# A change to a kernel

A Trainium2 kernel in raw Bass. Each change is traced through the code before it is run; then its result is given, and at the end why.

## The inputs

From the reference program:

~~~python
kernel_name = 'mk_prb_d4_jaxref_r8_e1c631'
~~~

The reference program's inputs, by name, type and shape:

~~~text
L0_attn_x: float32 [16, 256, 128]
L0_attn_w_q: float32 [16, 64, 128]
L0_attn_w_k: float32 [16, 64, 128]
L0_attn_w_v: float32 [16, 64, 128]
L0_attn_w_o: float32 [128, 1024]
L0_ffn_gate_w: float32 [128, 8]
L0_ffn_gate_b: float32 [8]
L0_ffn_w1: float32 [8, 128, 512]
L0_ffn_b1: float32 [8, 512]
L0_ffn_w2: float32 [8, 512, 128]
L0_ffn_b2: float32 [8, 128]
L1_attn_W_qkv: float32 [128, 384]
L1_attn_b_qkv: float32 [384]
L1_ffn_Wqkv: float32 [6, 128, 3072]
L1_ffn_q_scale: float32 [6, 64]
L1_ffn_k_scale: float32 [6, 64]
L1_ffn_Wo: float32 [6, 1024, 128]
L1_ffn_ln_g: float32 [6, 128]
L1_ffn_ln_b: float32 [6, 128]
L1_ffn_W1: float32 [6, 128, 682]
L1_ffn_b1: float32 [6, 682]
L1_ffn_W2: float32 [6, 341, 128]
L1_ffn_b2: float32 [6, 128]
L2_attn_Wq: float32 [128, 128]
L2_attn_bq: float32 [128]
L2_attn_Aq: float32 [8, 128]
L2_attn_Bq: float32 [128, 8]
L2_attn_Wk: float32 [128, 128]
L2_attn_bk: float32 [128]
L2_attn_Ak: float32 [8, 128]
L2_attn_Bk: float32 [128, 8]
L2_attn_Wv: float32 [128, 128]
L2_attn_bv: float32 [128]
L2_attn_Av: float32 [8, 128]
L2_attn_Bv: float32 [128, 8]
L2_attn_Wo: float32 [128, 128]
L2_attn_bo: float32 [128]
L2_attn_Ao: float32 [8, 128]
L2_attn_Bo: float32 [128, 8]
L2_ffn_w1: float32 [512, 128]
L2_ffn_b1: float32 [512]
L2_ffn_w2: float32 [128, 512]
L2_ffn_b2: float32 [128]
L3_attn_W_in: float32 [128, 384]
L3_attn_b_in: float32 [384]
L3_attn_W_out: float32 [128, 128]
L3_attn_b_out: float32 [128]
L3_attn_gamma: float32 [128]
L3_attn_beta: float32 [128]
L3_ffn_gate_w: float32 [8, 128]
L3_ffn_gate_proj_w: float32 [8, 256, 128]
L3_ffn_up_proj_w: float32 [8, 256, 128]
L3_ffn_down_proj_w: float32 [8, 128, 256]
~~~

## The kernel

This version passes the check below. Parts that the changes do not touch are left out, as marked.

~~~python
from contextlib import ExitStack
import numpy as np
import concourse.bass as bass
from concourse import mybir
F32 = mybir.dt.float32
BF16 = mybir.dt.bfloat16
ACT = mybir.ActivationFunctionType
ALU = mybir.AluOpType
X_AXIS = mybir.AxisListType.X
XY_AXIS = mybir.AxisListType.XY
D = 128
SEQ = 256
TOK = 16 * SEQ
GT = 512
NG = TOK // GT
NT = TOK // 128
HEADS = 16
# ... lines 18 to 21 left out
START = 1
# ... lines 23 to 36 left out
    def sb(self, name, shape, dt=F32):
        return self.ctx.enter_context(self.nc.sbuf_tensor(f"{self.name}_{name}", shape, dt))
    def ps(self, name, shape, dt=F32):
        return self.ctx.enter_context(self.nc.psum_tensor(f"{self.name}_{name}_ps", shape, dt))
    def sems(self, names):
        new = [self.nc.alloc_semaphore(f"{self.name}_{n}") for n in names.split()]
        self.semaphores += new
        return new
# ... lines 45 to 51 left out
        raw = s.sb("raw", [128, IN["c_bf"].shape[1]])
# ... lines 53 to 66 left out
            ve.tensor_copy(R["head_ones"][:, :], raw[:, raw.shape[1] - 128:]).then_inc(cast, 1)
            ve.wait_ge(cast, START + 4)
def norm_stage(nc, R, name, again=False):
# ... lines 70 to 102 left out
def attn8_stage(nc, R, name, W, scale, affine=False, rope=False, project=False, residual=False):
    R8 = 32
    with Stage(nc, name) as s:
        xs = s.sb("xs", [128, GT])
        wq, wk = s.sb("wq", [128, 4, 128]), s.sb("wk", [128, 4, 128])
        wv, vb = s.sb("wv", [128, D]), s.sb("vb", [128, D])
        qkb, low = s.sb("qkb", [128, 8]), s.sb("low", [128, 2])
        full = s.sb("full", [128, 2, GT])
# ... lines 111 to 134 stand in the diff
            yt = s.sb("yt", [128, GT])
# ... lines 136 to 155 left out
        ident = R["ident"]
        identb = R["ident_bf"]
# ... lines 158 to 164 stand in the diff
                sp.dma_start(dst[:, :, :], src).then_inc(loaded, 16)
            sp.dma_start(wv[:, :], W["wv"]).then_inc(loaded, 16)
            sp.dma_start(vb[:, :], W["vb"].broadcast_to([128, D])).then_inc(loaded, 16)
# ... lines 168 to 189 left out
        def _(pe):
# ... lines 191 to 198 left out
            def scores(g, u):
                b, a = divmod(u, 4)
                for pair in range(2):
# ... lines 202 to 207 left out
                    for j in (2 * pair, 2 * pair + 1):
                        p = slice(R8 * j, R8 * j + R8)
                        for t in range(2):
                            at = b * SEQ + t * 128
                            mm = pe.matmul(s_ps[:, j, t * SEQ:(t + 1) * SEQ], qk[p, a, at:at + 128],
                                           qk[p, 4 + a, b * SEQ:(b + 1) * SEQ], start=True, stop=True)
# ... lines 214 to 228 stand in the diff
                    pe.wait_ge(v_ready, START + g + 1)
                else:
                    pe.wait_ge(q2_ready, START + g * 8 + u)
                if u == turn_out_at + 1:
                    pe.wait_ge(x_added if not project else ot_ready, START + g * 2 + 1)
                for t in range(2):
                    mm = pe.transpose(mt_ps[:, t * 128:(t + 1) * 128],
                                      mpad[:, u % 2, t, :, :].rearrange("p j r -> p (j r)"), identb)
                mm.then_inc(mt_done, 1)
            def turned_scores(g, u, j):
                b, a = divmod(u, 4)
                pe.wait_ge(q2_ready, START + g * 8 + u + 1)
                p = slice(R8 * j, R8 * j + R8)
                n = 4 * u + j
                pe.wait_ge(e_ready, START + (g * 32 + n - 1 if n >= 2 else g * 32))
                for k in range(2):
                    at = b * SEQ + k * 128
                    mm = pe.matmul(st_ps[:, j % 2, k * SEQ:(k + 1) * SEQ], qk[p, 4 + a, at:at + 128],
# ... lines 247 to 257 stand in the diff
                        pe.wait_ge(mix_ready, START + g * 4 + 2 * b + t + 1)
                        for h in range(HEADS):
# ... lines 260 to 262 left out
            with pe.Fori(0, NG) as g:
# ... lines 264 to 283 left out
                turn_max(g, 0)
# ... lines 285 to 290 stand in the diff
                        if u < 8:
                            turned_scores(g, u, j)
                        if u > 0:
# ... lines 294 to 299 stand in the diff
                    pe.matmul(st_ps[:, 0, :], wo[:, :], ot[:, :], start=True, stop=True).then_inc(y_done, 1)
        @block.scalar
        def _(act):
            act.preload_act_table_set(LN_EXP)
            act.wait_ge(loaded, START + 16 * n_load)
            def exps(g, u):
                for j in range(4):
                    act.wait_ge(st_done, START + g * 32 + 4 * u + j + 1)
                    act.wait_ge(pv_done, START + (g * 32 + 4 * (u - 2) + j + 1 if u >= 2 else g * 32))
                    act.activation(e[:, u % 2, j, :], st_ps[:, j % 2, :], ACT.Exp, scale=scale).then_inc(e_ready, 1)
            with act.Fori(0, NG) as g:
# ... lines 311 to 315 left out
                for i in range(8):
                    if i >= 2:
                        act.wait_ge(qk_ready, START + g * 8 + i - 1)
                    if rope:
                        act.wait_ge(t_ready, START + g * 24 + 3 * i + 3)
                        act.activation(high[:, i % 2, :], t1[:, i % 2, :], ACT.Copy).then_inc(high_ready, 1)
                    else:
# ... lines 323 to 336 stand in the diff
                if rope:
                    for i in range(8):
                        pool.wait_ge(t_ready, START + g * 24 + 3 * i + 2)
# ... lines 340 to 350 stand in the diff
        def _(ve):
            ve.wait_ge(loaded, START + 16 * n_load)
            ve.wait_ge(zeroed, START + 3)
# ... lines 354 to 359 left out
            def maxima(g, u):
# ... lines 361 to 366 left out
                ve.wait_ge(max_ready, START + g * 16 + 2 * u + 2)
                if u >= 2:
                    ve.wait_ge(mt_done, START + g * 8 + u - 1)
# ... lines 370 to 383 stand in the diff
                if project:
                    ve.tensor_copy(ot[:, b * SEQ:(b + 1) * SEQ], m_ps[:, 256:512]).then_inc(ot_ready, 1)
# ... lines 386 to 388 left out
            with ve.Fori(0, NG) as g:
                for i in range(8):
# ... lines 391 to 403 left out
# ... lines 404 to 412 stand in the diff
                    if u < 8:
                        ve.wait_ge(mt_done, START + g * 8 + u + 1)
                        if u >= 2:
# ... lines 416 to 428 stand in the diff
                    ve.tensor_scalar(yt[:, :], st_ps[:, 0, :], wob[:, 0:1], None, ALU.add).then_inc(aux, 1)
                    ve.wait_ge(aux, START + g + 1 + 4 * nw)
                    ve.tensor_tensor(x[:, at_group(g)], x[:, at_group(g)], yt[:, :], ALU.add).then_inc(x_added, 1)
# ... lines 432 to 434 left out
DH = 64
NB = HEADS * DH // 128
class Geometry:
# ... lines 438 to 458 stand in the diff
        def scores(pe, n, u):
# ... lines 460 to 466 stand in the diff
                          kt[:, i, p, b * SEQ:b * SEQ + 128], start=True, stop=False)
                pe.matmul(s_ps[:, bank, 0:128], ident_bf, geo.mask_q0, start=False, stop=True)
                lo, hi = 128, 128 + geo.n_q1
                pe.matmul(s_ps[:, bank, lo:hi], qt[:, i, b * SEQ + 128:b * SEQ + SEQ],
                          kt[:, i, p, b * SEQ + geo.first_key:(b + 1) * SEQ], start=True, stop=False)
# ... lines 472 to 520 stand in the diff
            ve.wait_ge(sem["s_done"], START + n * NU + u + 1)
# ... lines 522 to 573 stand in the diff
def attn64_stage(nc, R, name, W, scale):
    with Stage(nc, name) as s:
        T = attn64_tiles(s)
        xs = s.sb("xs", [128, GT])
# ... lines 578 to 584 stand in the diff
        s_ps, st_ps = T["s_ps"], T["st_ps"]
# ... lines 586 to 591 left out
        def _(pe):
            pe.wait_ge(sem["loaded"], START + 64)
            pe.wait_ge(sem["zeroed"], START + 3)
            with pe.Fori(0, NG) as g:
                pe.wait_ge(sem["xs_ready"], START + g + 1)
                pe.wait_ge(sem["ot_ready"], START + g * NB)
# ... lines 598 to 600 left out
                        pe.wait_ge(sem["proj_ready"], START + g * 16 + i - 3)
                    pe.matmul(s_ps[:, i % 4, :], w[:, c * 128:(c + 1) * 128], xs[:, :], start=True, stop=True).then_inc(sem["proj_done"], 1)
                for i in range(8):
                    t, half = divmod(i, 2)
                    pe.wait_ge(sem["v_ready"], START + (g * 8 + i - 1 if i >= 2 else g * 8))
                    if i == 0:
                        pe.wait_ge(sem["x_added"], START + g)
                    pe.matmul(st_ps[:, half, :], xs[:, t * 128:(t + 1) * 128], wv[:, half * 512:(half + 1) * 512], start=True, stop=True).then_inc(sem["v_done"], 1)
                pe.wait_ge(sem["proj_ready"], START + g * 16 + 16)
# ... lines 610 to 627 stand in the diff
                        pe.wait_ge(sem["ot_ready"], START + g * NB + i)
                        pe.matmul(st_ps[:, 0, :], wo[:, (i - 1) * 128:i * 128], ot[:, (i - 1) % 2, :], start=(i == 1), stop=False)
                pe.wait_ge(sem["ot_ready"], START + g * NB + NB)
                pe.matmul(st_ps[:, 0, :], wo[:, (NB - 1) * 128:], ot[:, (NB - 1) % 2, :], start=False, stop=True).then_inc(sem["y_done"], 1)
        @block.scalar
        def _(act):
            act.preload_act_table_set(LN_EXP)
            with act.Fori(0, NG) as g:
                act.wait_ge(sem["v_done"], START + g * 8)
                act.activation(xs[:, :], xn[:, at_group(g)], ACT.Copy).then_inc(sem["xs_ready"], 1)
# ... lines 638 to 653 stand in the diff
        def _(ve):
            ve.wait_ge(sem["zeroed"], START + 3)
            with ve.Fori(0, NG) as g:
                for i in range(8):
                    t, half = divmod(i, 2)
# ... lines 659 to 669 stand in the diff
                        core.normalise(ve, g, u - 1)
                for i in range(NB):
                    ve.wait_ge(sem["ot_done"], START + g * NB + i + 1)
                    ve.tensor_copy(ot[:, i % 2, :], s_ps[:, i % 4, :]).then_inc(sem["ot_ready"], 1)
                ve.wait_ge(sem["y_done"], START + g + 1)
                ve.tensor_tensor(x[:, at_group(g)], x[:, at_group(g)], st_ps[:, 0, :], ALU.add).then_inc(sem["x_added"], 1)
def gate_stage(nc, R, name, W, capacity):
    NE = 8
    with Stage(nc, name) as s:
        wg, bias = s.sb("wg", [128, NE]), s.sb("bias", [128, NE])
# ... lines 680 to 682 left out
        first = s.sb("first", [128, NE])
# ... lines 684 to 727 left out
            done(ve.tensor_copy(first[:, :], R["first"]))
# ... lines 729 to 776 left out
def experts_stage(nc, R, name, W, gated):
    NE = 8
# ... lines 779 to 788 left out
        (loaded, xs_ready, cs_ready, h_done, h_ready, y_done, acc_step, f_done, x_added, init_done, ct_ready, ct_done, sg_ready) = s.sems(
            "loaded xs_ready cs_ready h_done h_ready y_done acc_step f_done x_added init_done ct_ready ct_done sg_ready")
# ... lines 791 to 797 left out
        x, xn, comb, ident = R["x"], R["xn"], R["comb"], R["ident"]
# ... lines 799 to 916 left out
        loaded, summed, scaled, signed, h_done, h_ready, y_done, yt_ready, x_added = s.sems(
            "loaded summed scaled signed h_done h_ready y_done yt_ready x_added")
# ... lines 919 to 972 left out
def local_stage(nc, R, name, W):
    with Stage(nc, name) as s:
        T = attn64_tiles(s)
# ... lines 976 to 987 left out
        rn = s.sb("rn", [128, 2, GT])
# ... lines 989 to 1002 stand in the diff
        s_ps, st_ps, o_ps = T["s_ps"], T["st_ps"], T["o_ps"]
        k_raw = T["on"][:, :, :].rearrange("p t c -> p (t c)").rearrange("p (i t) -> p i t", i=NB)
        raw = [qt, k_raw]
        two = lambda ap: ap.rearrange("p (b t) -> p b t", b=2)
        @block.sync
        def _(sp):
# ... lines 1009 to 1017 left out
# ... lines 1018 to 1024 stand in the diff
                for i in range(16):
                    a, c = divmod(i, NB)
                    bank = 2 * (i % 2)
# ... lines 1028 to 1038 left out
                for i in range(8):
                    t, half = divmod(i, 2)
                    if i >= 2:
# ... lines 1042 to 1062 stand in the diff
                        pe.wait_ge(sem["ot_ready"], START + n * NB + i)
                        pe.matmul(st_ps[:, 0, :], wo[:, (i - 1) * 128:i * 128], ot[:, (i - 1) % 2, :], start=(i == 1), stop=False)
                pe.wait_ge(sem["ot_ready"], START + n * NB + NB)
                pe.matmul(st_ps[:, 0, :], wo[:, (NB - 1) * 128:], ot[:, (NB - 1) % 2, :], start=False, stop=True).then_inc(sem["y_done"], 1)
# ... lines 1067 to 1072 left out
                pe.matmul(st_ps[:, i % 2, :], R["head_ones"][:, :], sq[:, i % 2, :], start=True, stop=True).then_inc(sem["norm_done"], 1)
# ... lines 1074 to 1094 left out
            with pe.Fori(0, DEPTH) as d:
# ... lines 1096 to 1108 left out
                for i in range(3):
# ... lines 1110 to 1116 stand in the diff
                    last = act.activation(xs[64:128, b * SEQ + 1:(b + 1) * SEQ], y[64:128, bass.ds(g * GT + b * SEQ, SEQ - 1)], ACT.Copy)
                last.then_inc(ready, 1)
            def inverse_norms(n, i):
                act.wait_ge(sem["norm_done"], START + n * 16 + i + 1)
# ... lines 1121 to 1127 stand in the diff
                act.activation(kt[64:128, i, 1, :], k_raw[64:128, i, :], ACT.Copy).then_inc(sem["k_ready"], 1)
            def attn(n, g, d):
# ... lines 1130 to 1142 left out
                for i in range(8):
                    if i < 4:
                        spread_k(n, 4 + i)
# ... lines 1146 to 1154 stand in the diff
                    shift(xs2[:, k, :], g2 * 2 + k, sem["shifted"])
# ... lines 1156 to 1168 left out
            with act.Fori(0, DEPTH) as d:
# ... lines 1170 to 1178 left out
                with act.Fori(0, NG) as g:
                    n = d * NG + g
                    for i, (a, b) in enumerate(FB):
                        act.wait_ge(sem["up_done"], START + n * 3 + i + 1)
# ... lines 1183 to 1195 stand in the diff
                    for i in range(16):
                        pool.wait_ge(sem["m_ready"], START + n * 32 + 2 * i + 2)
# ... lines 1198 to 1210 stand in the diff
                    if i >= 2:
# ... lines 1212 to 1221 left out
                core.maxima(ve, n, 0)
# ... lines 1223 to 1232 stand in the diff
                        ve.wait_ge(sem["k_ready"], START + n * 8 + 8)
# ... lines 1234 to 1236 left out
                    ve.wait_ge(sem["ot_done"], START + n * NB + i + 1)
                    ve.tensor_copy(ot[:, i % 2, :], s_ps[:, i % 4, :]).then_inc(sem["ot_ready"], 1)
                ve.wait_ge(sem["y_done"], START + n + 1)
# ... lines 1240 to 1277 left out
                ve.tensor_tensor(x[:, at_group(g)], x[:, at_group(g)], y[:, at_group(g)], ALU.add).then_inc(sem["x_added"], 1)
def store_stage(nc, R, out):
    with Stage(nc, "store") as s:
        (stored,) = s.sems("stored")
        block = s.block()
        @block.sync
# ... lines 1284 to 1291 stand in the diff
        R = {"x": sb("x_res", [128, TOK]), "xn": sb("xn_res", [128, TOK]), "ident": sb("ident", [128, 128]),
             "mean_w": sb("mean_w", [128, 128]), "eps": sb("eps", [128, 1]), "comb": sb("comb", [128, NT, 8]),
             "head_ones": sb("head_ones", [128, 128]), "c_bf": sb("consts_bf", [128, sum(w for _, w in CONST_BF)], BF16)}
        at, C = 0, {}
        for n, w in CONST_BF:
# ... lines 1297 to 1303 stand in the diff
        if "attn0" in stages:
# ... lines 1305 to 1341 left out
    T = lambda w: np.ascontiguousarray(np.asarray(w).T)
# ... lines 1343 to 1393 left out
    for i, (lo, hi) in enumerate(FB):
# ... lines 1395 to 1415 left out
def constants():
# ... lines 1417 to 1431 stand in the diff
    C["head_ones"] = (i // 64 == j // 64).astype(f)
# ... lines 1433 to 1448 left out
    both = lambda a, sign: np.tile(np.concatenate([a * sign, a], 1), (1, 2)).T
# ... lines 1450 to 1454 left out
def kernel(**inputs):
# ... lines 1456 to 1459 left out
    IN = {n: nc.dram_tensor(n, a.shape, mybir.dt.from_np(a.dtype), kind="ExternalInput").ap() for n, a in arrays.items()}
# ... lines 1461 to 1464 left out
~~~

## The check

Each version is built for the chip and then run in the instruction-level simulator with its race detector on. The run must end, and the outputs must be finite and agree with the reference within bounds. A version can fail by a data race, a semaphore race, a deadlock, NaN or inf, wrong values, a read of memory that it has not written, or a refusal by the build. The simulator fills memory that was never written with NaN and refuses most reads of bytes that still belong to an earlier tile.

## Change 1, to the kernel above

~~~diff
--- before.py
+++ after.py
@@ -111,24 +111,26 @@
         high = s.sb("high", [128, 2, GT], BF16)
         qk = s.sb("qk", [128, 8, GT], BF16)
         q2 = s.sb("q2", [128, 2, SEQ], BF16)
-        zero = s.sb("zero", [128, 1])
-        v = s.sb("v", [128, 4, HEADS, 9])
+        v = s.sb("v", [128, 4, 4, 640])
+        head_cols = v[:, :, :, :].rearrange("p t a (j c) -> p t a j c", c=160)
+        otr = s.sb("otr", [128, SEQ])
         negmax = s.sb("negmax", [128, 2, 2, 4])
         mpad = s.sb("mpad", [128, 2, 2, 4, 32], BF16)
         e = s.sb("e", [128, 2, 4, 2 * SEQ])
-        rden = s.sb("rden", [128, 2, HEADS])
-        on = s.sb("on", [128, 2, D])
+        rden = s.sb("rden", [128, 2, 4])
+        on = s.sb("on", [128, 2, 2, D])
         ot = s.sb("ot", [128, GT])
         s_ps = s.ps("s", [128, 4, 512])
         st_ps = s.ps("st", [128, 2, 512])
-        o_ps = s.ps("o", [128, 2, HEADS, 9])
+        o_ps = s.ps("o", [128, 512])
+        o_rows, o_toks = o_ps[:, 0:SEQ], o_ps[:, SEQ:512]
         m_ps = s.ps("m", [128, 512])
         (loaded, zeroed, xs_ready, proj_done, full_ready, high_ready, qk_ready, v_done, v_ready, s_done, max_ready,
          mhi_ready, mpad_ready, mt_done, q2_ready, st_done, e_ready, pv_done, rden_ready, on_ready, ot_done,
-         ot_ready, y_done, x_added, aux, tmp_ready) = s.sems(
+         ot_ready, y_done, x_added, aux, tmp_ready, otr_ready, toks_done) = s.sems(
             "loaded zeroed xs_ready proj_done full_ready high_ready qk_ready v_done v_ready s_done max_ready "
             "mhi_ready mpad_ready mt_done q2_ready st_done e_ready pv_done rden_ready on_ready ot_done "
-            "ot_ready y_done x_added aux tmp_ready")
+            "ot_ready y_done x_added aux tmp_ready otr_ready toks_done")
         n_load = 6
         if project:
             wo, wob = s.sb("wo", [128, D]), s.sb("wob", [128, 1])
@@ -158,7 +160,7 @@
         x, xn = R["x"], R["xn"]
         mt_ps = m_ps[:, :].bitcast(BF16)
         nw = 1 if W.get("lora") else 0
-        turn_out_at = 5 if project else 6
+        turn_out_at = 6 if project else 7
         @block.sync
         def _(sp):
             for dst, src in ((wq, W["wq"]), (wk, W["wk"])):
@@ -214,15 +216,18 @@
                     mm.then_inc(s_done, 1)
             def values(g, u, j):
                 b, a = divmod(u, 4)
-                h = 4 * a + j
                 pe.wait_ge(e_ready, START + g * 32 + 4 * u + j + 1)
-                if a == 0 and j == 0:
-                    pe.wait_ge(on_ready, START + g * 2 + b)
+                if j == 0:
+                    pe.wait_ge(on_ready, START + g * 8 + u)
+                for k in range(2):
+                    mm = pe.matmul(o_rows, v[:, 2 * b + k, a, 128 * j:128 * j + 128], e[:, u % 2, j, k * SEQ:(k + 1) * SEQ],
+                                   start=(j == 0 and k == 0), stop=(j == 3 and k == 1))
+                mm.then_inc(pv_done, 1)
+            def turn_values(g, u):
+                pe.wait_ge(otr_ready, START + g * 8 + u + 1)
                 for t in range(2):
-                    for k in range(2):
-                        mm = pe.matmul(o_ps[:, t, h, :], e[:, u % 2, j, k * SEQ + t * 128:k * SEQ + t * 128 + 128],
-                                       v[:, 2 * b + k, h, :], start=(k == 0), stop=(k == 1))
-                mm.then_inc(pv_done, 1)
+                    mm = pe.transpose(o_toks[:, t * 128:(t + 1) * 128], otr[:, t * 128:(t + 1) * 128], ident[:, :])
+                mm.then_inc(toks_done, 1)
             def turn_max(g, u):
                 pe.wait_ge(mpad_ready, START + g * 8 + u + 1)
                 if u == 0:
@@ -247,11 +252,11 @@
                                    q2[p, u % 2, :], start=True, stop=True)
                 mm.then_inc(st_done, 1)
             def turn_out(g, b):
-                pe.wait_ge(q2_ready, START + g * 8 + (turn_out_at + 1 if b == 0 else 8))
+                pe.wait_ge(q2_ready, START + g * 8 + (turn_out_at if b == 0 else 8))
                 if project:
-                    pe.wait_ge(on_ready, START + g * 2 + b + 1)
+                    pe.wait_ge(on_ready, START + g * 8 + 4 * b + 4)
                     for t in range(2):
-                        mm = pe.transpose(m_ps[:, 256 + t * 128:384 + t * 128], on[:, t, :], ident[:, :])
+                        mm = pe.transpose(m_ps[:, 256 + t * 128:384 + t * 128], on[:, b, t, :], ident[:, :])
                     mm.then_inc(ot_done, 1)
                 else:
                     for t in range(2):
@@ -285,6 +290,8 @@
                 for u in range(9):
                     if u < 7:
                         scores(g, u + 1)
+                    if u > 1:
+                        turn_values(g, u - 2)
                     if u == turn_out_at:
                         turn_out(g, 0)
                     for j in range(4):
@@ -294,6 +301,7 @@
                             values(g, u - 1, j)
                     if u < 7:
                         turn_max(g, u + 1)
+                turn_values(g, 7)
                 turn_out(g, 1)
                 if project:
                     pe.wait_ge(ot_ready, START + g * 2 + 2)
@@ -323,14 +331,20 @@
                         act.wait_ge(proj_done, START + g * 8 + i + 1)
                         act.activation(full[:, i % 2, :], s_ps[:, i % 4, :], ACT.Identity, bias=qkb[:, i:i + 1]).then_inc(full_ready, 1)
                         act.activation(high[:, i % 2, :], s_ps[:, i % 4, :], ACT.Identity, bias=qkb[:, i:i + 1]).then_inc(high_ready, 1)
-                for u in range(8):
-                    exps(g, u)
+                for u in range(9):
+                    if u < 8:
+                        exps(g, u)
+                    if u > 0:
+                        act.wait_ge(pv_done, START + g * 32 + 4 * u)
+                        act.activation(otr[:, :], o_rows, ACT.Copy).then_inc(otr_ready, 1)
         @block.gpsimd
         def _(pool):
             pool.memset(mpad[:, :, :, :, :], 0.0).then_inc(zeroed, 1)
-            pool.memset(v[:, :, :, :], 1.0).then_inc(zeroed, 1)
-            pool.memset(zero[:, :], 0.0).then_inc(zeroed, 1)
-            pool.wait_ge(zeroed, START + 3)
+            pool.memset(v[:, :, :, :], 0.0).then_inc(zeroed, 1)
+            pool.wait_ge(zeroed, START + 2)
+            for t in range(4):
+                ones = pool.memset(head_cols[:, t, :, :, 8:16], 1.0)
+            ones.then_inc(zeroed, 1)
             if not rope and project:
                 return
             with pool.Fori(0, NG) as g:
@@ -340,11 +354,11 @@
                         pool.tensor_tensor(t1[:, i % 2, :], t1[:, i % 2, :], t2[:, i % 2, :], ALU.add).then_inc(t_ready, 1)
                 if not project:
                     for b in range(2):
-                        pool.wait_ge(on_ready, START + g * 2 + b + 1)
+                        pool.wait_ge(on_ready, START + g * 8 + 4 * b + 4)
                         pool.wait_ge(ot_done, START + g * 2 + b)
                         for t in range(2):
                             pool.tensor_tensor(mix[:, t, :, :].rearrange("p h (s d) -> p h s d", d=8),
-                                               on[:, t, :].rearrange("p (h d) -> p h d", h=HEADS).unsqueeze(2).to_broadcast([128, HEADS, 16, 8]),
+                                               on[:, b, t, :].rearrange("p (h d) -> p h d", h=HEADS).unsqueeze(2).to_broadcast([128, HEADS, 16, 8]),
                                                mix_mask[:, :].rearrange("p (s d) -> p s d", d=8).unsqueeze(1).to_broadcast([128, HEADS, 16, 8]),
                                                ALU.mult).then_inc(mix_ready, 1)
         @block.vector
@@ -370,14 +384,15 @@
                 ve.tensor_copy(mpad[:, u % 2, :, :, 24], negmax[:, u % 2, :, :]).then_inc(mhi_ready, 1)
                 ve.wait_ge(mhi_ready, START + g * 8 + u + 1)
                 ve.tensor_tensor(mpad[:, u % 2, :, :, 25], negmax[:, u % 2, :, :], mpad[:, u % 2, :, :, 24], ALU.subtract).then_inc(mpad_ready, 1)
-            def normalise(g, b):
-                ve.wait_ge(pv_done, START + g * 32 + 16 * b + 16)
-                ve.reciprocal(rden[:, :, :], o_ps[:, :, :, 8]).then_inc(rden_ready, 1)
-                ve.wait_ge(rden_ready, START + g * 2 + b + 1)
-                ve.wait_ge(ot_done, START + g * 2 + b)
+            def normalise(g, u):
+                b, a = divmod(u, 4)
+                ve.wait_ge(toks_done, START + g * 8 + u + 1)
+                toks = o_toks.rearrange("p (t j c) -> p t j c", t=2, j=4)
+                ve.reciprocal(rden[:, :, :], toks[:, :, :, 8]).then_inc(rden_ready, 1)
+                ve.wait_ge(rden_ready, START + g * 8 + u + 1)
                 for t in range(2):
-                    nn = ve.tensor_tensor(on[:, t, :].rearrange("p (h d) -> p h d", h=HEADS), o_ps[:, t, :, 0:8],
-                                          rden[:, t, :].unsqueeze(2).to_broadcast([128, HEADS, 8]), ALU.mult)
+                    nn = ve.tensor_tensor(on[:, b, t, a * 32:(a + 1) * 32].rearrange("p (j d) -> p j d", j=4), toks[:, t, :, 0:8],
+                                          rden[:, t, :].unsqueeze(2).to_broadcast([128, 4, 8]), ALU.mult)
                 nn.then_inc(on_ready, 1)
             def keep_out(g, b):
                 ve.wait_ge(ot_done, START + g * 2 + b + 1)
@@ -404,9 +419,9 @@
                     ve.scalar_tensor_tensor(qk[:, i, :], high[:, i % 2, :], low[:, i // 4:i // 4 + 1], src[:, i % 2, :],
                                             ALU.mult, ALU.add).then_inc(qk_ready, 1)
                 ve.wait_ge(v_done, START + g + 1)
-                vbb = vb[:, :].rearrange("p (h d) -> p h d", h=HEADS)
+                vbb = vb[:, :].rearrange("p (a j d) -> p a j d", a=4, j=4)
                 for t in range(4):
-                    vv = ve.tensor_tensor(v[:, t, :, 0:8], m_ps[:, t * D:(t + 1) * D].rearrange("p (h d) -> p h d", h=HEADS), vbb, ALU.add)
+                    vv = ve.tensor_tensor(head_cols[:, t, :, :, 0:8], m_ps[:, t * D:(t + 1) * D].rearrange("p (a j d) -> p a j d", a=4, j=4), vbb, ALU.add)
                 vv.then_inc(v_ready, 1)
                 maxima(g, 0)
                 for u in range(9):
@@ -416,13 +431,13 @@
                             ve.wait_ge(st_done, START + g * 32 + 4 * u - 4)
                         a = u % 4
                         ve.tensor_tensor(q2[:, u % 2, :], qk[:, a, (u // 4) * SEQ:(u // 4 + 1) * SEQ], mt_ps[:, 0:SEQ], ALU.add).then_inc(q2_ready, 1)
+                    if u > 1:
+                        normalise(g, u - 2)
                     if u < 7:
                         maxima(g, u + 1)
                     if u == turn_out_at:
                         keep_out(g, 0)
-                    if u == 4:
-                        normalise(g, 0)
-                normalise(g, 1)
+                normalise(g, 7)
                 keep_out(g, 1)
                 if project:
                     ve.wait_ge(y_done, START + g + 1)
@@ -438,21 +453,16 @@
     def __init__(self, R, band):
         m = R["masks"]
         if band:
-            self.first_key, self.last_query = 96, 160
+            self.first_key, self.q1_from = 96, 0
             self.mask_q0, self.mask_q1 = m["band"], m["band_q1"]
-            self.mask_k0, self.mask_k1 = m["band_k0"], m["band_t"]
-            self.q1_from = 0
         else:
-            self.first_key, self.last_query = 0, 256
+            self.first_key, self.q1_from = 0, 128
             self.mask_q0 = self.mask_q1 = m["causal"]
-            self.mask_k0 = self.mask_k1 = m["causal_t"]
-            self.q1_from = 128
         self.n_q1 = 256 - self.first_key
-def attn64_core(nc, R, s, T, geo, scale, sem):
-    qt, kt, v, on, negmax, mpad, mt, e = (T[n] for n in ("qt", "kt", "v", "on", "negmax", "mpad", "mt", "e"))
-    s_ps, st_ps, o_ps = T["s_ps"], T["st_ps"], T["o_ps"]
-    ident_bf, ones_rows = R["ident_bf"], R["pair_rows"]
-    turned = [s_ps[:, 2 * slot, 384:512].bitcast(BF16) for slot in range(2)]
+def attn64_core(nc, R, T, geo, sem):
+    qt, kt, v, on, negmax, e, et, rden = (T[n] for n in ("qt", "kt", "v", "on", "negmax", "e", "et", "rden"))
+    s_ps, et_ps, o_ps = T["s_ps"], T["st_ps"], T["o_ps"]
+    ident_bf, ident = R["ident_bf"], R["ident"]
     NU = 16
     class Core:
         @staticmethod
@@ -460,7 +470,7 @@
             i, b = divmod(u, 2)
             slot = u % 2
             if u >= 2:
-                pe.wait_ge(sem["mt_ready"], START + n * NU + u - 1)
+                pe.wait_ge(sem["e_ready"], START + n * NU + u - 1)
             for p in range(2):
                 bank = 2 * slot + p
                 pe.matmul(s_ps[:, bank, 0:128], qt[:, i, b * SEQ:b * SEQ + 128],
@@ -472,49 +482,52 @@
                 mm = pe.matmul(s_ps[:, bank, lo + geo.q1_from:hi], ident_bf, geo.mask_q1, start=False, stop=True)
             mm.then_inc(sem["s_done"], 1)
         @staticmethod
-        def turn_max(pe, n, u):
-            pe.wait_ge(sem["mpad_ready"], START + n * NU + u + 1)
-            for t in range(2):
-                mm = pe.transpose(turned[u % 2][:, t * 128:(t + 1) * 128],
-                                  mpad[:, u % 2, t, :, :].rearrange("p h r -> p (h r)"), ident_bf)
-            mm.then_inc(sem["mt_done"], 1)
+        def turn_probs(pe, n, u):
+            pe.wait_ge(sem["e_ready"], START + n * NU + u + 1)
+            for p in range(2):
+                if u >= 1:
+                    pe.wait_ge(sem["et_ready0" if p == 0 else "et_ready1"], START + n * NU + u)
+                for k in range(3):
+                    mm = pe.transpose(et_ps[:, p, k * 128:(k + 1) * 128], e[:, u % 2, p, k * 128:(k + 1) * 128], ident[:, :])
+            mm.then_inc(sem["et_done"], 1)
         @staticmethod
-        def turned_scores(pe, n, u, p):
+        def values(pe, n, u):
             i, b = divmod(u, 2)
-            pe.wait_ge(sem["mt_ready"], START + n * NU + u + 1)
-            if 2 * u + p >= 2:
-                pe.wait_ge(sem["e_ready"], START + (n * NU + u) * 2 + p - 1)
-            n0 = geo.last_query
-            for k, (lo, hi, q0) in enumerate(((0, n0, 0), (n0, n0 + 128, 128))):
-                mask = (geo.mask_k0, geo.mask_k1)[k]
-                nm = mask.shape[1]
-                pe.matmul(st_ps[:, p, lo:hi], kt[:, i, p, b * SEQ + k * 128:b * SEQ + k * 128 + 128],
-                          qt[:, i, b * SEQ + q0:b * SEQ + q0 + hi - lo], start=True, stop=False)
-                pe.matmul(st_ps[:, p, lo:hi], ones_rows[p], mt[:, u % 2, q0:q0 + hi - lo], start=False, stop=False)
-                mm = pe.matmul(st_ps[:, p, lo:lo + nm], ident_bf, mask, start=False, stop=True)
-            mm.then_inc(sem["st_done"], 1)
-        @staticmethod
-        def values(pe, n, u, p):
-            i, b = divmod(u, 2)
-            pe.wait_ge(sem["e_ready"], START + (n * NU + u) * 2 + p + 1)
             if u >= 2:
                 pe.wait_ge(sem["o_read"], START + n * NU + u - 1)
-            n0 = geo.last_query
-            h = 2 * i + p
-            out = lambda t, m=128: o_ps[0:m, u % 2, (2 * t + p) * 65:(2 * t + p + 1) * 65]
-            pe.matmul(out(0), e[:, u % 2, p, 0:128], v[:, 2 * b, h, :], start=True, stop=True)
-            pe.matmul(out(1), e[:, u % 2, p, n0:n0 + 128], v[:, 2 * b + 1, h, :], start=True, stop=(n0 < 256))
-            m = n0 - 128
-            mm = pe.matmul(out(1, m), e[:, u % 2, p, 128:n0], v[:, 2 * b, h, :], start=False, stop=True,
-                           skip_group_check=(n0 < 256))
+            for p in range(2):
+                pe.wait_ge(sem["et_ready0" if p == 0 else "et_ready1"], START + n * NU + u + 1)
+                h = 2 * i + p
+                out = lambda t: o_ps[:, u % 2, (2 * t + p) * 65:(2 * t + p + 1) * 65]
+                w = lambda k: et[:, u % 2, p, k * 128:(k + 1) * 128]
+                pe.matmul(out(0), w(0), v[:, 2 * b, h, :], start=True, stop=True)
+                pe.matmul(out(1), w(1), v[:, 2 * b, h, :], start=True, stop=False)
+                mm = pe.matmul(out(1), w(2), v[:, 2 * b + 1, h, :], start=False, stop=True)
             mm.then_inc(sem["pv_done"], 1)
         @staticmethod
-        def exps(act, n, u, p):
-            act.wait_ge(sem["st_done"], START + (n * NU + u) * 2 + p + 1)
+        def exps(act, n, u):
+            slot = u % 2
+            act.wait_ge(sem["max_ready"], START + n * NU + u + 1)
             if u >= 2:
-                act.wait_ge(sem["pv_done"], START + (n * NU + u - 2) * 2 + p + 1)
-            w = geo.last_query + 128
-            act.activation(e[:, u % 2, p, 0:w], st_ps[:, p, 0:w], ACT.Exp, scale=scale).then_inc(sem["e_ready"], 1)
+                act.wait_ge(sem["et_done"], START + n * NU + u - 1)
+            for p in range(2):
+                bank = 2 * slot + p
+                act.activation(e[:, slot, p, 0:128], s_ps[:, bank, 0:128], ACT.Exp, bias=negmax[:, slot, 0, p:p + 1])
+                last = act.activation(e[:, slot, p, 128 + geo.first_key:384], s_ps[:, bank, 128:128 + geo.n_q1], ACT.Exp,
+                                      bias=negmax[:, slot, 1, p:p + 1])
+            last.then_inc(sem["e_ready"], 1)
+        @staticmethod
+        def keep_probs0(act, n, u):
+            act.wait_ge(sem["et_done"], START + n * NU + u + 1)
+            if u >= 2:
+                act.wait_ge(sem["pv_done"], START + n * NU + u - 1)
+            act.activation(et[:, u % 2, 0, :], et_ps[:, 0, 0:384], ACT.Copy).then_inc(sem["et_ready0"], 1)
+        @staticmethod
+        def keep_probs1(ve, n, u):
+            ve.wait_ge(sem["et_done"], START + n * NU + u + 1)
+            if u >= 2:
+                ve.wait_ge(sem["pv_done"], START + n * NU + u - 1)
+            ve.tensor_copy(et[:, u % 2, 1, :], et_ps[:, 1, 0:384]).then_inc(sem["et_ready1"], 1)
         @staticmethod
         def maxima(ve, n, u):
             slot = u % 2
@@ -522,52 +535,37 @@
             banks = s_ps[:, 2 * slot:2 * slot + 2, :]
             ve.tensor_reduce(negmax[:, slot, 0, :], banks[:, :, 0:128], X_AXIS, ALU.max, negate=True)
             ve.tensor_reduce(negmax[:, slot, 1, :], banks[:, :, 128:128 + geo.n_q1], X_AXIS, ALU.max, negate=True).then_inc(sem["max_ready"], 1)
-            ve.wait_ge(sem["max_ready"], START + n * NU + u + 1)
-            if u >= 2:
-                ve.wait_ge(sem["mt_done"], START + n * NU + u - 1)
-            ve.tensor_copy(mpad[:, slot, :, :, 0], negmax[:, slot, :, :]).then_inc(sem["mhi_ready"], 1)
-            ve.wait_ge(sem["mhi_ready"], START + n * NU + u + 1)
-            ve.tensor_tensor(mpad[:, slot, :, :, 1], negmax[:, slot, :, :], mpad[:, slot, :, :, 0], ALU.subtract).then_inc(sem["mpad_ready"], 1)
-        @staticmethod
-        def keep_max(ve, n, u):
-            ve.wait_ge(sem["mt_done"], START + n * NU + u + 1)
-            if u >= 2:
-                ve.wait_ge(sem["st_done"], START + (n * NU + u - 1) * 2)
-            ve.tensor_copy(mt[:, u % 2, :], turned[u % 2]).then_inc(sem["mt_ready"], 1)
         @staticmethod
         def normalise(ve, n, u):
             i, b = divmod(u, 2)
-            T_ = T["rden"]
-            ve.wait_ge(sem["pv_done"], START + (n * NU + u) * 2 + 2)
+            ve.wait_ge(sem["pv_done"], START + n * NU + u + 1)
             o = o_ps[:, u % 2, 0:260].rearrange("q (t d) -> q t d", t=4)
-            ve.reciprocal(T_[:, u % 2, :], o[:, :, 64]).then_inc(sem["rden_ready"], 1)
+            ve.reciprocal(rden[:, u % 2, :], o[:, :, 64]).then_inc(sem["rden_ready"], 1)
             ve.wait_ge(sem["rden_ready"], START + n * NU + u + 1)
             for t in range(2):
                 dst = on[:, 2 * b + t, i * 128:(i + 1) * 128].rearrange("q (h d) -> q h d", h=2)
                 nn = ve.tensor_tensor(dst, o[:, 2 * t:2 * t + 2, 0:64],
-                                      T_[:, u % 2, 2 * t:2 * t + 2].unsqueeze(2).to_broadcast([128, 2, 64]), ALU.mult)
+                                      rden[:, u % 2, 2 * t:2 * t + 2].unsqueeze(2).to_broadcast([128, 2, 64]), ALU.mult)
             nn.then_inc(sem["o_read"], 1)
         @staticmethod
         def turn_out(pe, n, i):
             if i == 0:
-                pe.wait_ge(sem["max_ready"], START + n * NU + NU)
+                pe.wait_ge(sem["e_ready"], START + n * NU + NU)
                 pe.wait_ge(sem["o_read"], START + n * NU + NU)
             if i >= 4:
                 pe.wait_ge(sem["ot_ready"], START + n * NB + i - 3)
             for t in range(4):
-                mm = pe.transpose(s_ps[:, i % 4, t * 128:(t + 1) * 128], on[:, t, i * 128:(i + 1) * 128], R["ident"][:, :])
+                mm = pe.transpose(s_ps[:, i % 4, t * 128:(t + 1) * 128], on[:, t, i * 128:(i + 1) * 128], ident[:, :])
             mm.then_inc(sem["ot_done"], 1)
     return Core
-CORE_SEMS = ("max_ready s_done mpad_ready mhi_ready mt_done mt_ready st_done e_ready pv_done o_read rden_ready "
-             "ot_done ot_ready").split()
+CORE_SEMS = "max_ready s_done e_ready et_done et_ready0 et_ready1 pv_done o_read rden_ready ot_done ot_ready".split()
 def named(s, names):
     return dict(zip(names, s.sems(" ".join(names))))
 def attn64_tiles(s):
     return {
         "qt": s.sb("qt", [128, NB, GT]), "kt": s.sb("kt", [128, NB, 2, GT]),
         "v": s.sb("v", [128, 4, HEADS, DH + 1]), "on": s.sb("on", [128, 4, HEADS * DH]),
-        "negmax": s.sb("negmax", [128, 2, 2, 2]), "mpad": s.sb("mpad", [128, 2, 2, 2, 64], BF16),
-        "mt": s.sb("mt", [128, 2, SEQ], BF16), "e": s.sb("e", [128, 2, 2, 384]),
+        "negmax": s.sb("negmax", [128, 2, 2, 2]), "e": s.sb("e", [128, 2, 2, 384]), "et": s.sb("et", [128, 2, 2, 384]),
         "rden": s.sb("rden", [128, 2, 4]), "ot": s.sb("ot", [128, 2, GT]),
         "s_ps": s.ps("s", [128, 4, 512]), "st_ps": s.ps("st", [128, 2, 512]), "o_ps": s.ps("o", [128, 2, 512]),
     }
@@ -578,7 +576,7 @@
         wq, wk, wv, wo = (s.sb(n, [128, HEADS * DH]) for n in ("wq", "wk", "wv", "wo"))
         geo = Geometry(R, band=False)
         sem = named(s, CORE_SEMS + ["loaded", "zeroed", "xs_ready", "proj_done", "proj_ready", "v_done", "v_ready", "y_done", "x_added"])
-        core = attn64_core(nc, R, s, T, geo, scale, sem)
+        core = attn64_core(nc, R, T, geo, sem)
         block = s.block()
         x, xn = R["x"], R["xn"]
         qt, kt, v, ot = T["qt"], T["kt"], T["v"], T["ot"]
@@ -610,18 +608,13 @@
                 pe.wait_ge(sem["v_ready"], START + g * 8 + 8)
                 core.scores(pe, g, 0)
                 core.scores(pe, g, 1)
-                core.turn_max(pe, g, 0)
                 for u in range(17):
                     if u < 16:
-                        core.turned_scores(pe, g, u, 0)
-                        core.turned_scores(pe, g, u, 1)
-                    if u < 15:
-                        core.turn_max(pe, g, u + 1)
+                        core.turn_probs(pe, g, u)
                     if u < 14:
                         core.scores(pe, g, u + 2)
                     if u > 0:
-                        core.values(pe, g, u - 1, 0)
-                        core.values(pe, g, u - 1, 1)
+                        core.values(pe, g, u - 1)
                 for i in range(NB):
                     core.turn_out(pe, g, i)
                     if i >= 1:
@@ -638,16 +631,19 @@
                 for i in range(16):
                     act.wait_ge(sem["proj_done"], START + g * 16 + i + 1)
                     if i < NB:
-                        act.activation(qt[:, i, :], s_ps[:, i % 4, :], ACT.Copy).then_inc(sem["proj_ready"], 1)
+                        act.activation(qt[:, i, :], s_ps[:, i % 4, :], ACT.Copy, scale=scale).then_inc(sem["proj_ready"], 1)
                     else:
                         act.activation(kt[0:64, i - NB, 0, :], s_ps[0:64, i % 4, :], ACT.Copy)
                         act.activation(kt[64:128, i - NB, 1, :], s_ps[64:128, i % 4, :], ACT.Copy).then_inc(sem["proj_ready"], 1)
+                core.exps(act, g, 0)
+                core.exps(act, g, 1)
                 for u in range(16):
-                    for p in range(2):
-                        core.exps(act, g, u, p)
+                    core.keep_probs0(act, g, u)
+                    if u < 14:
+                        core.exps(act, g, u + 2)
         @block.gpsimd
         def _(pool):
-            pool.memset(T["mpad"][:, :, :, :, :], 0.0).then_inc(sem["zeroed"], 1)
+            pool.memset(T["e"][:, :, :, :], 0.0).then_inc(sem["zeroed"], 1)
             pool.memset(v[:, :, :, :], 1.0).then_inc(sem["zeroed"], 1)
             pool.memset(kt[:, :, :, :], 0.0).then_inc(sem["zeroed"], 1)
         @block.vector
@@ -659,11 +655,10 @@
                     ve.wait_ge(sem["v_done"], START + g * 8 + i + 1)
                     ve.tensor_copy(v[:, t, 8 * half:8 * half + 8, 0:DH], st_ps[:, half, :].rearrange("p (h d) -> p h d", h=8)).then_inc(sem["v_ready"], 1)
                 core.maxima(ve, g, 0)
-                core.keep_max(ve, g, 0)
                 core.maxima(ve, g, 1)
                 for u in range(17):
-                    if u < 15:
-                        core.keep_max(ve, g, u + 1)
+                    if u < 16:
+                        core.keep_probs1(ve, g, u)
                     if u < 14:
                         core.maxima(ve, g, u + 2)
                     if u > 0:
@@ -989,14 +984,14 @@
         xc, sqx, rstd = m1, sq, m2
         xg = T["qt"][:, :, :].rearrange("p i t -> p (i t)")
         gl, h = s.sb("gl", [128, 3, GT]), s.sb("h", [128, 3, GT])
-        ten, tiny = s.sb("ten", [128, 1]), s.sb("tiny", [128, 1])
+        ten, thirteen, tiny = s.sb("ten", [128, 1]), s.sb("thirteen", [128, 1]), s.sb("tiny", [128, 1])
         geo = Geometry(R, band=True)
         sem = named(s, CORE_SEMS + [
             "loaded", "zeroed", "attn_w", "mlp_w", "tab_ready", "xs_ready", "proj_done", "rot_done", "squared", "m_ready",
             "summed", "norm_done", "norm_ln", "rn_ready", "qk_ready", "k_ready", "v_done",
             "v_ready", "y_done", "y_added", "mean_done", "centred", "sqx_ready", "var_done", "ln_done", "rstd_ready", "xg_step",
             "xg_ready", "shifted", "up_done", "gl_ready", "h_ready", "out_done", "out_added", "x_added"])
-        core = attn64_core(nc, R, s, T, geo, 8.0, sem)
+        core = attn64_core(nc, R, T, geo, sem)
         block = s.block()
         x, y = R["x"], R["xn"]
         qt, kt, v, ot = T["qt"], T["kt"], T["v"], T["ot"]
@@ -1018,7 +1013,7 @@
             sp.wait_ge(sem["loaded"], START + 16)
         @block.tensor
         def _(pe):
-            pe.wait_ge(sem["zeroed"], START + 6)
+            pe.wait_ge(sem["zeroed"], START + 7)
             def attn(n):
                 pe.wait_ge(sem["xs_ready"], START + n + 1)
                 pe.wait_ge(sem["ot_ready"], START + n * NB)
@@ -1042,21 +1037,16 @@
                         pe.wait_ge(sem["v_ready"], START + n * 8 + i - 1)
                     pe.matmul(o_ps[:, half, :], xs[:, t * 128:(t + 1) * 128], wv[:, half * 512:(half + 1) * 512], start=True, stop=True).then_inc(sem["v_done"], 1)
                 pe.wait_ge(sem["norm_ln"], START + n * 16 + 16)
-                core.turn_max(pe, n, 0)
                 for u in range(17):
                     if u < 16:
-                        core.turned_scores(pe, n, u, 0)
-                        core.turned_scores(pe, n, u, 1)
-                    if u < 15:
-                        core.turn_max(pe, n, u + 1)
+                        core.turn_probs(pe, n, u)
                     if u < 14:
                         pe.wait_ge(sem["k_ready"], START + n * 8 + u // 2 + 2)
                         core.scores(pe, n, u + 2)
                     if u == 1:
                         pe.wait_ge(sem["v_ready"], START + n * 8 + 8)
                     if u > 0:
-                        core.values(pe, n, u - 1, 0)
-                        core.values(pe, n, u - 1, 1)
+                        core.values(pe, n, u - 1)
                 for i in range(NB):
                     core.turn_out(pe, n, i)
                     if i >= 1:
@@ -1110,7 +1100,7 @@
                     down(d * NG + NG - 1, i)
         @block.scalar
         def _(act):
-            act.wait_ge(sem["zeroed"], START + 6)
+            act.wait_ge(sem["zeroed"], START + 7)
             def shift(xs, g, ready):
                 act.activation(xs[0:64, :], y[0:64, at_group(g)], ACT.Copy)
                 for b in range(2):
@@ -1121,7 +1111,7 @@
                 act.wait_ge(sem["qk_ready"], START + n * 16 + max(0, i - 1))
                 act.activation(rn[:, i % 2, :], st_ps[:, i % 2, :], ACT.Ln, scale=float(2 ** 20), bias=tiny[:, :]).then_inc(sem["norm_ln"], 1)
                 act.wait_ge(sem["norm_ln"], START + n * 16 + i + 1)
-                act.activation(rn[:, i % 2, :], rn[:, i % 2, :], ACT.Exp, scale=-0.5, bias=ten[:, :]).then_inc(sem["rn_ready"], 1)
+                act.activation(rn[:, i % 2, :], rn[:, i % 2, :], ACT.Exp, scale=-0.5, bias=(thirteen if i < NB else ten)[:, :]).then_inc(sem["rn_ready"], 1)
             def spread_k(n, i):
                 act.wait_ge(sem["qk_ready"], START + n * 16 + 8 + i + 1)
                 act.activation(kt[0:64, i, 0, :], k_raw[0:64, i, :], ACT.Copy)
@@ -1146,9 +1136,12 @@
                     t, half = divmod(i, 2)
                     act.wait_ge(sem["v_done"], START + n * 8 + i + 1)
                     act.activation(v[:, t, 8 * half:8 * half + 8, 0:DH], o_ps[:, half, :].rearrange("p (h d) -> p h d", h=8), ACT.Copy).then_inc(sem["v_ready"], 1)
+                core.exps(act, n, 0)
+                core.exps(act, n, 1)
                 for u in range(16):
-                    for p in range(2):
-                        core.exps(act, n, u, p)
+                    core.keep_probs0(act, n, u)
+                    if u < 14:
+                        core.exps(act, n, u + 2)
             def layer_norm(m, g2, d):
                 act.wait_ge(sem["centred"], START + m * 2)
                 for k in range(2):
@@ -1183,13 +1176,14 @@
                         act.activation(gl[0:b - a, i, :], banks[i][0:b - a, :], ACT.Gelu, bias=cols[0:b - a, 5 + i:6 + i]).then_inc(sem["gl_ready"], 1)
         @block.gpsimd
         def _(pool):
-            pool.memset(T["mpad"][:, :, :, :, :], 0.0).then_inc(sem["zeroed"], 1)
+            pool.memset(T["e"][:, :, :, :], 0.0).then_inc(sem["zeroed"], 1)
             pool.memset(v[:, :, :, :], 1.0).then_inc(sem["zeroed"], 1)
             pool.memset(kt[:, :, :, :], 0.0).then_inc(sem["zeroed"], 1)
             pool.memset(tiny[:, :], 1e-24).then_inc(sem["zeroed"], 1)
             pool.memset(xs2[:, :, :], 0.0).then_inc(sem["zeroed"], 1)
             pool.memset(ten[:, :], float(10 * np.log(2.0))).then_inc(sem["zeroed"], 1)
-            pool.wait_ge(sem["zeroed"], START + 6)
+            pool.memset(thirteen[:, :], float(13 * np.log(2.0))).then_inc(sem["zeroed"], 1)
+            pool.wait_ge(sem["zeroed"], START + 7)
             with pool.Fori(0, DEPTH) as d:
                 with pool.Fori(0, NG) as g:
                     n = d * NG + g
@@ -1198,13 +1192,13 @@
                         pool.tensor_tensor(raw[i // NB][:, i % NB, :], m1[:, i % 2, :], m2[:, i % 2, :], ALU.add).then_inc(sem["summed"], 1)
         @block.vector
         def _(ve):
-            ve.wait_ge(sem["zeroed"], START + 6)
+            ve.wait_ge(sem["zeroed"], START + 7)
             ve.wait_ge(sem["loaded"], START + 16)
             def scale_block(n, i):
                 a, c = divmod(i, NB)
                 ve.wait_ge(sem["rn_ready"], START + n * 16 + i + 1)
                 ve.wait_ge(sem["summed"], START + n * 16 + i + 1)
-                ve.scalar_tensor_tensor(raw[a][:, c, :], rn[:, i % 2, :], 1e12, raw[a][:, c, :], ALU.min, ALU.mult).then_inc(sem["qk_ready"], 1)
+                ve.scalar_tensor_tensor(raw[a][:, c, :], rn[:, i % 2, :], 8e12 if a == 0 else 1e12, raw[a][:, c, :], ALU.min, ALU.mult).then_inc(sem["qk_ready"], 1)
             def attn(n, g):
                 for i in range(16):
                     a, c = divmod(i, NB)
@@ -1223,10 +1217,9 @@
                 scale_block(n, 14)
                 core.maxima(ve, n, 1)
                 scale_block(n, 15)
-                core.keep_max(ve, n, 0)
                 for u in range(17):
-                    if u < 15:
-                        core.keep_max(ve, n, u + 1)
+                    if u < 16:
+                        core.keep_probs1(ve, n, u)
                     if u < 14:
                         core.maxima(ve, n, u + 2)
                     if u == 1:
@@ -1284,8 +1277,8 @@
         def _(sp):
             sp.dma_start(out, R["x"][:, :]).then_inc(stored, 16)
             sp.wait_ge(stored, START + 16)
-CONST_BF = [("ident", 128), ("causal", 128), ("causal_t", 128), ("band", 128), ("band_q1", 160), ("band_k0", 160),
-            ("band_t", 128), ("pair_rows", 256), ("upper", 128), ("ones", 128), ("first", 8), ("head_ones", 128)]
+CONST_BF = [("ident", 128), ("causal", 128), ("band", 128), ("band_q1", 160),
+            ("upper", 128), ("ones", 128), ("first", 8), ("head_ones", 128)]
 def build(nc, IN, out, stages):
     with ExitStack() as ctx:
         sb = lambda n, shape, dt=F32: ctx.enter_context(nc.sbuf_tensor(n, shape, dt))
@@ -1297,7 +1290,7 @@
             C[n] = R["c_bf"][:, at:at + w]
             at += w
         R["masks"] = C
-        R["ident_bf"], R["pair_rows"], R["upper_bf"], R["ones_bf"], R["first"] = C["ident"], [C["pair_rows"][:, 0:128], C["pair_rows"][:, 128:256]], C["upper"], C["ones"], C["first"]
+        R["ident_bf"], R["upper_bf"], R["ones_bf"], R["first"] = C["ident"], C["upper"], C["ones"], C["first"]
         load_stage(nc, R, IN)
         if "norm0" in stages:
             norm_stage(nc, R, "norm0")
@@ -1417,15 +1410,11 @@
     f = np.float32
     i, j = np.arange(128)[:, None], np.arange(128)[None, :]
     m = lambda bad: np.where(bad, NEG, 0.0).astype(f)
-    C = {"ident": np.eye(128, dtype=f), "causal": m(j > i), "causal_t": m(i > j)}
+    C = {"ident": np.eye(128, dtype=f), "causal": m(j > i)}
     band = lambda q, k: m((k > q) | (k < q - 32))
     j160 = np.arange(160)[None, :]
-    C["band"], C["band_t"] = band(i, j), band(j, i)
+    C["band"] = band(i, j)
     C["band_q1"] = band(128 + i, 96 + j160)
-    C["band_k0"] = band(j160, i)
-    pr = np.zeros((128, 2, 128), f)
-    pr[[0, 1], 0] = pr[[64, 65], 1] = 1.0
-    C["pair_rows"] = pr.reshape(128, 256)
     C["upper"] = (i <= j).astype(f)
     C["ones"] = np.ones((128, 128), f)
     C["first"] = np.broadcast_to(np.arange(8, 0, -1).astype(f), (128, 8))
~~~

### Trace

1. Diff in order.
   - attn8 tiles: `zero` goes. `v` becomes [128,4,4,640] with view `head_cols`, `otr` is new, `rden` shrinks, `on` gains a b axis. `o_ps` becomes one 512-column tensor split into `o_rows` and `o_toks`. New semaphores are `otr_ready` and `toks_done`.
   - `turn_out_at` goes from 5/6 to 6/7.
   - `values` accumulates four heads into `o_rows`; `turn_values` is new; `turn_out` has new waits on `q2_ready` and `on_ready`.
   - The PE loop gains `turn_values`, the Scalar loop a copy into `otr`, Pool new memsets, and Vector a per-unit `normalise`.
   - attn64 core: the turned maxima and second score pass go. Probabilities are transposed through `et_ps` and kept in `et`; `keep_probs0` and `keep_probs1` are new.
   - The attn64 and local loops follow, with q scaled in advance, a `thirteen` constant, and `zeroed` 6 to 7. Unused constants go.

2. Do the windows in `v` mix heads? Head j's data starts at column 160j of 640, and its window is 128j to 128j+127, so the data sits at 32j. Head j+1 is at 32j+160, which is past 127. Head j-1 ends at 32j-144, which is below 0 for j up to 3. The remaining columns are zero from the memset. The rows 32j..32j+8 of `o_rows` are therefore head j's values and denominator, and `toks` with c=32 reads offsets 0..7 and 8. The layout is right.

3. Who initialises `v`? Pool zeros it, then `pool.wait_ge(zeroed, START + 2)`, then four ones memsets, the last raising the count to 3. Vector's `ve.wait_ge(zeroed, START + 3)` precedes its write of columns 0..7. All window bytes are written.

4. Accumulation bits in the single `o_ps` bank: the Trainium skill's PSUM page says a starting matmul clears the bits of the whole bank on the quadrants it writes. Do transposes into `o_toks` fall inside an open `o_rows` group? In PE iteration u, `turn_values(g, u - 2)` is issued before the j loop holding `values(g, u - 1, j)`. The group opens at j=0 and closes at j=3 of one trip, and only `turned_scores` into `st_ps` is interleaved. No bits are lost.

5. Engines meeting in the `o_ps` bank.
   - `values(u)` at j=0 waits `on_ready` START+8g+u, so normalise(u-1) has finished reading.
   - Scalar's copy waits `pv_done` for all four heads.
   - `turn_values(u)` waits `otr_ready` u+1.
   - normalise(u) waits `toks_done` u+1.
   - For g=1, u=0 the first wait is START+8, the last normalise of group 0.
   - `otr` is overwritten only after `pv_done` of a later unit, whose values waited on the normalise of the previous one.

   This chain is serial.

6. Does it deadlock? At PE trip 2, `turn_values(0)` needs Scalar's trip-1 copy. That follows exps(1) and `pv_done` 4, both served by PE trip 1. values(1) in trip 2 then needs normalise(0), which Vector does in its trip 2 after the q2 add, whose `mt_done` 3 came from the end of PE trip 1. At the tail, PE's `turn_values(g, 7)` follows Scalar's u=8 copy, and Vector's `normalise(g, 7)` follows that. Printed waits close.

7. `turn_out` and the `m_ps` bank. `m_ps` is [128,512] fp32, one bank. `mt_ps` is its bf16 view, and `turn_max` fills its first 256 bf16 columns. Vector reads it in `ve.tensor_tensor(q2[...], qk[...], mt_ps[:, 0:SEQ], ALU.add)`. With project, `turn_out` writes `m_ps[:, 256 + t * 128:384 + t * 128]`, the same bank and all quadrants.

   Which q2 reads must be over first? PE trip 5 ends with `if u < 7: turn_max(g, u + 1)`, that is turn_max(6). In trip 6 come scores(7), turn_values(4), then `if u == turn_out_at: turn_out(g, 0)` with project's value 6. So the outstanding reader is q2 of unit 6, which makes `q2_ready` 8g+7.

8. The wait is now `pe.wait_ge(q2_ready, START + g * 8 + (turn_out_at if b == 0 else 8))`, 8g+6 for b=0. That covers units 0..5 only. The old line gave 5+1=6 at trip 5, which covered unit 5, the unit last turned.

   Does another wait cover unit 6?
   - `on_ready` 8g+4 means normalise(3), done in Vector trip 5, before the q2 add of trip 6.
   - turn_values(4) waits `otr_ready` 8g+5, which is Scalar's copy of unit 4, needing values(4) and normalise(3). It does not involve q2(6).
   - turn_max(6) waits `mpad_ready`, which precedes q2(6).
   - `turned_scores(g, 6, j)`, with its `q2_ready` 8g+7, comes after `turn_out` in PE order.

   The waits of `scores` are in lines left out; the printed lines give scores(7) no reason to follow q2(6), as it writes `s_ps`.

9. So in trip 6 Vector, released by `mt_done` 8g+7, reads `m_ps` columns 0..127 while PE may transpose into columns 256..511 of that bank. The columns differ, but the skill's PSUM page counts a collision by bank and quadrant, not address. Timing may separate them, since scores(7) stands between, but no printed semaphore does.

10. The non-project path: `turn_out_at` is 7. turn_max(7) ends trip 6, and in trip 7 scores is not called (`if u < 7`). The wait is 8g+7, covering units 0..6, so q2(7) is uncovered. turn_values(5) depends on `otr_ready` 8g+6, whose values(5) needs normalise(4), in Vector trip 6. The `mix_ready` wait leads back to `on_ready` 8g+4. None reaches q2(7). That branch's output address is in left-out lines; `turn_max` guarding on `x_added` suggests the same bank. The project branch suffices for the finding.

11. Later `m_ps` use: turn_max(7) with project waits `ot_ready` 2g+1, and Vector's keep_out(0) runs in its trip 6 before needing turn_max(7). That is ordered. `turn_out(g, 1)` waits `q2_ready` 8g+8, all units.

12. attn64 core: `scores(u)` waits `e_ready` u-1, so Scalar has read the s banks, and exps itself followed `max_ready`. `turn_probs` waits each `et_ready` before rewriting its bank; bank 0 is read by Scalar and bank 1 by Vector. `values` waits both and `o_read`. `e` is reused after `et_done` u-1, and `et` after `pv_done` u-1. PE's `zeroed` wait reaches Scalar through `s_done` and `max_ready`. For the band, columns 128..223 of `e` stay zero, and 224+160=384 fills the rest.

13. Scaling: attn64 puts scale into q. In local, exp(13 ln 2) against exp(10 ln 2) gives a factor 8, and the clamp 8e12 matches. `zeroed` reaches 7 with seven increments. No value fault appears.

14. Weighing: the new attn64 path and the `o_ps` chain close. What remains is `turn_out(g, 0)` waiting one q2 count too few, leaving a PE write and a Vector read of one PSUM bank unordered. Values would likely survive because the columns are disjoint, so the forecast is that the race detector reports a PSUM bank conflict on `m_ps` in attn8.

Verdict before the run: it fails with a data race (chance of passing: 7 in 100).

### Result

The version failed with a data race.

~~~text
PsumBankConflict: PSUM bank conflict (core 0): PE WRITE(attn1_m_ps) and the earlier DVE READ(attn1_m_ps) both use PSUM bank 7, partitions 0-31, and nothing orders them: the earlier instruction is DVE instruction #1317 and engine PE is only synchronized with DVE instructions through #1316.
Prior Instruction I-3496 : DVE TensorTensor wait:S[attn1_st_done]>=R[DVE_tmp_3493] out=[dt.bfloat16@attn1_q2_set+256:[[512, 128], [1, 256]]] in=[dt.bfloat16@attn1_qk_set+1792:[[4096, 128], [1, 256]], dt.bfloat16@attn1_m_ps_set:[[1024, 128], [1, 256]]] op=AluOpType.add  update:S[attn1_q2_ready]++1
Current Instruction I-2861 :  PE Matmult wait:S[attn1_mix_ready]>=R[PE_tmp_2858] out=[dt.float32@attn1_m_ps_set+256:[[512, 128], [1, 8]]] in=[dt.float32@attn1_mix_sel_set:[[8, 128], [1, 8]], dt.float32@attn1_mix_set:[[4096, 128], [1, 128]]] start_tensor_calc=True stop_tensor_calc=True tile_size=(128, 128) tile_position=(0, 0) 
~~~

## Trying a fix

Step 10 found this: attn1's `mix_ready` matmul is `turn_out(g, 0)` without project. The DVE read (#1317) is q2 of unit 7: `q2_set+256` is slot 1, and 1792 = 3*512+256. PE is ordered only through #1316. Step 8 gives the same slip with project.

~~~diff
--- before.py
+++ after.py
@@ -253,5 +253,5 @@
                 mm.then_inc(st_done, 1)
             def turn_out(g, b):
-                pe.wait_ge(q2_ready, START + g * 8 + (turn_out_at if b == 0 else 8))
+                pe.wait_ge(q2_ready, START + g * 8 + (turn_out_at + 1 if b == 0 else 8))
                 if project:
                     pe.wait_ge(on_ready, START + g * 8 + 4 * b + 4)
~~~

The wait becomes 8g+8 without project and 8g+7 with it, so the last turned unit's q2 read precedes the write. No deadlock should follow: its `turn_max` ends the previous PE trip, and Vector does the q2 add before that trip's `normalise`. Without project the `x_added` guard in `turn_max` is now never reached, but `turn_out(g, 1)` follows `keep_out(g, 0)` through `mix_ready` and `on_ready`. A later fault, hidden so far in the local stage, is the remaining risk. Chance of passing: 83 in 100.

The patched version passed the check.

The pass confirms that one more `q2_ready` count closes the reported race and leaves nothing else that the check catches; the patched version was not run on a chip. It cures the fault. `turn_out(g, 0)` gives up its overlap with the last outstanding q2 add, and no more.

## Why change 1 failed

By the Trainium skill's page on PSUM, engines need order by bank and quadrant, even at disjoint columns. Before the change, `turn_out_at + 1` gave 7 at trip 6 without project and covered q2(6), the last unit turned. The change moved the call one trip later and dropped the `+ 1`, so its count stayed at 7 while q2(7) was outstanding. On a chip, by that page, overlapping accesses raise an error and spoil reads; how often these would overlap was not run.

The trace in hindsight. The forecast was right. The trace rested its finding on the project branch; step 10 names the pair that the message reports, and rules out `otr_ready` and `mix_ready` as cover. Its output address was inferred from a `turn_max` guard, and the message settles it. The project twin of steps 7 to 9 does not show in the message and was not run apart; in the patched version the same line gives 8g+7 there. Step 8 leaves the waits of `scores` open, and the result does not settle those. Step 14's reason that values would likely survive, the disjoint columns, does not hold on a chip: by the page named above a colliding read mostly returns wrong data at disjoint columns too.

To carry over. When a call is moved to another loop trip, recount the semaphore values it waits for against every read or write by another engine of the same PSUM bank and quadrant then outstanding, in each branch. Disjoint columns of one bank and quadrant give no protection.
